# A change to a kernel

A Trainium2 kernel in raw Bass. Each change is traced through the code before it is run; then its result is given, and at the end why.

## The inputs

From the reference program:

~~~python
kernel_name = 'mk_lm_tower_d2_tok_ids512_r4_9b88ed'
~~~

The reference program's inputs, by name, type and shape:

~~~text
x: int32 [4, 512]
L0_tok_token_emb: float32 [128, 128]
L0_tok_time_lin_w: float32 [64]
L0_tok_time_lin_b: float32 [64]
L0_tok_time_w: float32 [64]
L0_tok_time_b: float32 [64]
L0_tok_vel_w1: float32 [64]
L0_tok_vel_b1: float32 [64]
L0_tok_vel_w2: float32 [128, 64]
L0_tok_vel_b2: float32 [128]
L0_tok_vel_ln_g: float32 [128]
L0_tok_vel_ln_b: float32 [128]
L0_tok_dur_lin_w: float32 [64]
L0_tok_dur_lin_b: float32 [64]
L0_tok_dur_w: float32 [64]
L0_tok_dur_b: float32 [64]
L0_attn_Wq: float32 [1024, 128]
L0_attn_Wk: float32 [1024, 128]
L0_attn_Wv: float32 [1024, 128]
L0_attn_Wu: float32 [128, 1024]
L0_ffn_gfc1_w: float32 [128, 128]
L0_ffn_gfc1_b: float32 [128]
L0_ffn_gfc2_w: float32 [8, 128]
L0_ffn_gfc2_b: float32 [8]
L0_ffn_W1: float32 [512, 128]
L0_ffn_b1: float32 [512]
L0_ffn_W2: float32 [128, 512]
L0_ffn_b2: float32 [128]
L0_ffn_ln_g: float32 [128]
L0_ffn_ln_b: float32 [128]
L0_ffn_tv_W1: float32 [8, 512, 128]
L0_ffn_tv_b1: float32 [8, 512]
L0_ffn_tv_W2: float32 [8, 128, 512]
L0_ffn_tv_b2: float32 [8, 128]
L0_ffn_tv_ln_g: float32 [8, 128]
L0_ffn_tv_ln_b: float32 [8, 128]
L1_attn_w_q: float32 [128, 512]
L1_attn_w_k: float32 [128, 512]
L1_attn_w_v: float32 [128, 512]
L1_attn_w_out: float32 [512, 128]
L1_attn_b_out: float32 [128]
L1_ffn_w1: float32 [64, 128, 256]
L1_ffn_b1: float32 [64, 256]
L1_ffn_w2: float32 [64, 256, 128]
L1_ffn_b2: float32 [64, 128]
L1_ffn_router_w: float32 [128, 64]
L1_ffn_router_b: float32 [64]
~~~

## The kernel

This version passes the check below. Parts that the changes do not touch are left out, as marked.

~~~python
import math
import concourse.bass as bass
from concourse import mybir
from contextlib import ExitStack
F32 = mybir.dt.float32
F32R = mybir.dt.float32r
BF16 = mybir.dt.bfloat16
I32 = mybir.dt.int32
ALU = mybir.AluOpType
ACT = mybir.ActivationFunctionType
AX = mybir.AxisListType
B, S, D = 4, 512, 128
T = B * S
NC = T // 512
H = 8
DH1 = 64
F0 = 512
E0 = 8
E, HF, TOPK = 64, 256, 42
DROP = E - TOPK
PADS = -DROP % 8
VC = 6
LN_EPS = 1e-5
LAG = 3
P0 = 4 * F0 // 2 + 5
C_ID, C_ONES, C_MASK = 0, 128, 256
C_IDX, C_POS, C_POW, C_INC, C_VN, C_TN = 384, 390, 392, 424, 456, 496
C_ALL = 498
R_LW, R_LB, R_W, R_B, R_B2, R_G, R_BETA, R_ALL = 0, 128, 256, 384, 512, 640, 768, 896
K_VW1, K_VB1, K_GB1, K_LNG, K_LNB, K_TVG, K_TVB, K_BOUT, K_ALL = 0, 1, 2, 3, 4, 5, 13, 21, 22
def vocabulary_tower(nc, tok, consts, rows, cols, emb, vel_w2t, a0, gfc1t, gfc2t, gfc2b, ffn, a1, rw, rb, ew, eb2,
                     comb_dram, out):
    ctx = ExitStack()
    with ctx:
        def sb(name, shape, dt):
            return ctx.enter_context(nc.sbuf_tensor(name, shape, dt))
        def sem(name):
            return ctx.enter_context(nc.semaphore(name))
        HT = sb("residual", [128, T], F32)
        XN = sb("normed", [128, T], F32)
        XHI = sb("normed_hi", [128, T], F32R)
        XLO = sb("normed_lo", [128, T], F32R)
        CS = sb("constants", [128, C_ALL], F32)
        RW_ = sb("row_params", [128, R_ALL], F32)
        CP = sb("col_params", [128, K_ALL], F32)
        V2T = sb("vel_w2t", [64, 128], F32)
        IDB = sb("ident_bf16", [128, 128], BF16)
        MKB = sb("mask_bf16", [128, 128], BF16)
        FA = sb("arena_f32", [128, 21568], F32)
        RA = sb("arena_f32r", [128, 17408], F32R)
        SM = sb("small", [128, 256], F32)
        def fa(at, n):
            return FA[:, at:at + n]
        def ra(at, n):
            return RA[:, at:at + n]
        ident = CS[:, C_ID:C_ID + 128]
        mean_w = CS[:, C_ONES:C_ONES + 128]
        mask = CS[:, C_MASK:C_MASK + 128]
        SQ = [fa(512 * i, 512) for i in range(2)]
        STD = [fa(1024 + 512 * i, 512) for i in range(2)]
        TOKI = fa(2048, 2048).bitcast(I32)
        TOKF = fa(4096, 2048)
        TAB = fa(19501, 768)
        PH = fa(20269, 384)
        KQ = fa(20653, 384)
        VE = fa(21037, 128)
        VH = fa(21165, 40)
        VSQ = fa(21205, 128)
        THI, TLO = ra(0, 768), ra(768, 768)
        OH = [ra(11264 + 2048 * i, 2048) for i in range(2)]
        PB = [fa(2048 + 2048 * i, 2048).rearrange("p (i t) -> p i t", i=4) for i in range(2)]
        WL = fa(6144, 4096).rearrange("p (w c) -> p w c", w=4)
        XTM = ra(0, 4096)
        MN = ra(4096, 4096)
        XTB = ra(8192, 1024)
        QHI = [ra(11264 + 1024 * i, 512) for i in range(2)]
        QLO = [ra(11776 + 1024 * i, 512) for i in range(2)]
        PTHI = [ra(13312 + 1024 * i, 512) for i in range(2)]
        PTLO = [ra(13824 + 1024 * i, 512) for i in range(2)]
        OHI = [ra(15360 + 1024 * i, 512) for i in range(2)]
        OLO = [ra(15872 + 1024 * i, 512) for i in range(2)]
        NMAX = SM[:, 0:8]
        DEN = SM[:, 8:16]
        RDEN = SM[:, 16:24]
        TV = fa(10240, 9 * P0).rearrange("p (e c) -> p e c", e=9)
        WM = [fa(2048 + P0 * i, P0) for i in range(2)]
        H1F = [fa(4106 + 512 * i, 512) for i in range(2)]
        RES = [fa(19501 + 512 * i, 512) for i in range(2)]
# ... lines 89 to 91 left out
        GMB = fa(20669, 128)
        G1HI, G1LO = ra(0, 128), ra(128, 128)
        WSP = [ra(11264 + 2048 * i, 2048) for i in range(2)]
        H1HI = [ra(15360 + 1024 * i, 512) for i in range(2)]
        H1LO = [ra(15872 + 1024 * i, 512) for i in range(2)]
        GS = SM[:, 24:28]
        G = SM[:, 32:64].rearrange("p (b e) -> p b e", b=B)
        LNG, LNB = SM[:, 64:65], SM[:, 65:66]
        WRAW = [fa(6144 + 514 * i, 514) for i in range(2)]
        HG = [fa(2048 + 1024 * i, 1024) for i in range(4)]
        CB = [fa(10240 + 2048 * i, 2048) for i in range(2)]
        CT = FA[0:E, 14336:14336 + T]
        LG = fa(16384, 1024).rearrange("p (c e) -> p c e", c=16)
        PR = fa(17408, 1024).rearrange("p (c e) -> p c e", c=16)
        CW = fa(18432, 1024).rearrange("p (c e) -> p c e", c=16)
        KP = fa(19456, 1024).rearrange("p (c e) -> p c e", c=16)
        LW = fa(20480, 16 * (E + PADS)).rearrange("p (c e) -> p c e", c=16)
        RWT = fa(9220, E)
        RBT = fa(9284, E)
        EB2 = FA[0:E, 9348:9348 + 128]
        HHI = [ra(1024 * i, 1024) for i in range(2)]
        HLO = [ra(2048 + 1024 * i, 1024) for i in range(2)]
        WHI = [ra(4096 + 1024 * i, 512) for i in range(2)]
        WLO = [ra(4608 + 1024 * i, 512) for i in range(2)]
        V8 = SM[:, 72:80]
        RS16 = SM[:, 80:96]
        MX16 = SM[:, 96:112]
        RP16 = SM[:, 112:128]
        D16 = SM[:, 128:144]
        EPS = SM[:, 144:145]
        ONE = CS[:, C_POW:C_POW + 1]
        TN = CS[:, C_TN:C_TN + 2]
        O1, O2, SEM_, SEMC = SM[:, 148:149], SM[:, 149:150], SM[:, 150:151], SM[:, 151:152]
        VM, VV, VS, VR = SM[:, 152:153], SM[:, 153:154], SM[:, 154:155], SM[:, 155:156]
        TVS, T8 = SM[:, 156:158], SM[:, 160:168]
        PS = ctx.enter_context(nc.psum_tensor("banks", [128, 8 * 512], F32))
        def bank(i, n=1):
            return PS[:, 512 * i:512 * (i + n)]
        ld = {k: sem("ld_" + k) for k in ("tok", "const", "rows", "a0", "a1", "ffn", "moe")}
        dve_seq = sem("dve_seq")
        names = """tok_split onehot onehot_used tab_phase tab_sin vel_gelu vel_e vel_sq vel_std emb_tab emb_mm emb_out
            bf_ready eps_ready
            ln_mean ln_xc ln_sq ln_var ln_std ln_out ln_src x_hi x_lo
            xt_mm xt_hi xt_lo mn_mm mn_hi mn_lo
            rden p_pool zero_banks xtb_hi xtb_lo q_mm q_hi q_lo s_mm nmax exp p_done pt_mm pt_hi pt_lo av o_hi o_lo y_mm y_add
            gate_w gate_mm gate_sum gate_bc gate_g gate_done mod w_hi w_lo h1_mm h1_act h1_hi h1_lo y0_mm res0 lnp
            ffn_out logit_mm router dist probs pair comb comb_t comb_s comb_out seed
            wsplit h_mm gelu scaled hh hl down final out_done""".split()
        s = {k: sem(k) for k in names}
        wld = [sem(f"ld_expert{i}") for i in range(2)]
        cbd = [sem(f"ld_comb{i}") for i in range(2)]
        block = ctx.enter_context(nc.Block())
        def three(pe, o, w_hi, w_lo, x_hi, x_lo, start, stop, **kw):
            pe.matmul(o, w_hi, x_hi, start=start, stop=False, **kw)
            pe.matmul(o, w_hi, x_lo, start=False, stop=False, **kw)
            return pe.matmul(o, w_lo, x_hi, start=False, stop=stop, **kw)
        def bchunk(t, c):
            return t[:, 512 * c:512 * (c + 1)]
        ORDER = [[3, 2, 1, 0], [0, 1, 2, 3]]
        SBANK = [0, 1, 2, 5]
        def seen(layer, c):
            return 128 * (c + 1) if layer == 0 else 512
        def first_query(layer, j):
            return 128 * j if layer == 0 else 0
        @block.sync
        def _(sp):
            sp.dma_start(TOKI, tok.partition_broadcast(128)).then_inc(ld["tok"], 16)
            sp.dma_start(CS[:, :], consts).then_inc(ld["const"], 16)
            sp.dma_start(CP[:, :], cols).then_inc(ld["rows"], 16)
            sp.dma_start(RW_[:, :], rows.partition_broadcast(128)).then_inc(ld["rows"], 16)
            sp.dma_start(TAB[:, 0:128], emb).then_inc(ld["rows"], 16)
            sp.dma_start(V2T[:, :], vel_w2t).then_inc(ld["rows"], 16)
            sp.dma_start(WL, a0).then_inc(ld["a0"], 16)
            sp.dma_start(TV, ffn.rearrange("e p c -> p e c")).then_inc(ld["ffn"], 16)
            sp.wait_ge(s["emb_out"], 4)
            sp.dma_start(GF1, gfc1t).then_inc(ld["ffn"], 16)
            sp.dma_start(GF2, gfc2t).then_inc(ld["ffn"], 16)
            sp.dma_start(GF2B, gfc2b.partition_broadcast(128)).then_inc(ld["ffn"], 16)
            sp.wait_ge(s["mn_lo"], H)
            sp.wait_ge(s["mn_hi"], H)
            sp.dma_start(WL[0:DH1], a1).then_inc(ld["a1"], 16)
            sp.wait_ge(s["mn_lo"], 2 * H)
            sp.wait_ge(s["mn_hi"], 2 * H)
            sp.dma_start(RWT, rw).then_inc(ld["moe"], 16)
            sp.dma_start(RBT, rb.partition_broadcast(128)).then_inc(ld["moe"], 16)
            sp.dma_start(EB2, eb2).then_inc(ld["moe"], 16)
            sp.wait_ge(s["comb_s"], 4)
            sp.dma_start(comb_dram, CT).then_inc(s["comb_out"], 16)
            sp.wait_ge(s["comb_out"], 16)
            def expert(e, i):
                if not isinstance(e, int):
                    sp.wait_ge(s["gelu"], 4 * (e - 1))
                sp.dma_start(WRAW[i], ew[bass.ds(e, 1), :, :].rearrange("o p c -> (o p) c")).then_inc(wld[i], 16)
                if not isinstance(e, int):
                    sp.wait_ge(s["scaled"], 4 * (e - 1))
                sp.dma_start(CB[i], comb_dram[bass.ds(e, 1), :].rearrange("o t -> (o t)").partition_broadcast(128))\
                    .then_inc(cbd[i], 16)
            expert(0, 0)
            expert(1, 1)
            with sp.Fori(1, E // 2) as pair:
                expert(2 * pair, 0)
                expert(2 * pair + 1, 1)
            sp.wait_ge(s["final"], NC)
            sp.dma_start(out, HT[:, :]).then_inc(s["out_done"], 16)
            sp.wait_ge(s["out_done"], 16)
        @block.gpsimd
        def _(pool):
            def split_x(norm, n):
                for c in range(NC):
                    pool.wait_ge(s["ln_out"], NC * norm + c + 1)
                    nc.gpsimd.tensor_copy(bchunk(XHI, c), bchunk(XN, c)).then_inc(s["x_hi"], 1)
                    pool.wait_ge(s["x_hi"], NC * n + c + 1)
                    nc.gpsimd.tensor_tensor(bchunk(XLO, c), bchunk(XN, c), bchunk(XHI, c).bitcast(F32), ALU.subtract)\
                        .then_inc(s["x_lo"], 1)
            def attention(layer):
                w = [seen(layer, c) for c in ORDER[layer]]
                with pool.Fori(0, B) as b:
                    for h in range(H):
                        for c in range(3):
                            i = h % 2
                            pool.wait_ge(s["rden"], 4 * (H * B * layer + H * b + h) + c + 1)
                            nc.gpsimd.tensor_tensor(PB[i][:, c, 0:w[c]], PB[i][:, c, 0:w[c]],
                                                    RDEN[:, 4 * i + c:4 * i + c + 1].to_broadcast([128, w[c]]),
                                                    ALU.mult).then_inc(s["p_pool"], 1)
            split_x(0, 0)
            attention(0)
            split_x(1, 1)
            for m in range(4 * B):
                pool.wait_ge(s["h1_act"], m + 1)
                if m >= 2:
                    pool.wait_ge(s["y0_mm"], m - 1)
                nc.gpsimd.tensor_copy(H1HI[m % 2], H1F[m % 2]).then_inc(s["h1_hi"], 1)
                pool.wait_ge(s["h1_hi"], m + 1)
                nc.gpsimd.tensor_tensor(H1LO[m % 2], H1F[m % 2], H1HI[m % 2].bitcast(F32), ALU.subtract)\
                    .then_inc(s["h1_lo"], 1)
            split_x(3, 2)
            attention(1)
            split_x(4, 3)
            def split_weights(e, i):
                pool.wait_ge(wld[i], 8 * (e - i) + 16)
                nc.gpsimd.tensor_tensor(WHI[i], WRAW[i][:, 0:512], ONE.to_broadcast([128, 512]), ALU.mult)\
                    .then_inc(s["pair"], 1)
                pool.wait_ge(s["pair"], e + 1)
                nc.gpsimd.tensor_tensor(WLO[i], WRAW[i][:, 0:512], WHI[i].bitcast(F32), ALU.subtract)\
                    .then_inc(s["wsplit"], 1)
            for e in range(2):
                split_weights(e, e)
            with pool.Fori(1, E // 2) as pair:
                for i in range(2):
                    pool.wait_ge(s["down"], 4 * (2 * pair + i) - 4)
                    split_weights(2 * pair + i, i)
        @block.scalar
        def _(act):
            A = nc.scalar.activation
# ... lines 246 to 250 left out
            tab = TAB.rearrange("p (k d) -> p k d", k=VC)
            A(tab[:, 1:5, 64:128], PH[:, 0:256].rearrange("p (k d) -> p k d", k=4), ACT.Sin).then_inc(s["tab_sin"], 1)
            A(tab[:, 5, :], PH[:, 256:384], ACT.Sin).then_inc(s["tab_sin"], 1)
            act.wait_ge(s["vel_sq"], 1)
            act.wait_ge(s["eps_ready"], 1)
            A(VS[0:40], VV[0:40], ACT.Sqrt, bias=EPS[0:40]).then_inc(s["vel_std"], 1)
            for c in range(NC):
                act.wait_ge(s["emb_mm"], c + 1)
                A(bchunk(HT, c), bank(c), ACT.Copy).then_inc(s["emb_out"], 1)
            def norm(n):
                def square(c):
                    g = NC * n + c
                    act.wait_ge(s["ln_xc"], g + 1)
                    if g >= 2:
                        act.wait_ge(s["ln_var"], g - 1)
                    A(SQ[c % 2], bchunk(XN, c), ACT.Square).then_inc(s["ln_sq"], 1)
                def root(c):
                    g = NC * n + c
                    act.wait_ge(s["ln_var"], g + 1)
                    if g >= 2:
                        act.wait_ge(s["ln_out"], g - 1)
                    A(STD[c % 2], bank(2 + c % 2), ACT.Sqrt, bias=EPS).then_inc(s["ln_std"], 1)
                square(0)
                for c in range(NC):
                    if c + 1 < NC:
                        square(c + 1)
                    root(c)
            def tokens_out(layer):
                for c in range(NC):
                    act.wait_ge(s["xt_mm"], NC * layer + c + 1)
                    A(XTM[:, 1024 * c:1024 * c + 512], bank(4 + c), ACT.Copy).then_inc(s["xt_hi"], 1)
            def head_matrices(layer):
                scale = 1 / math.sqrt(D) if layer == 0 else 1 / math.sqrt(DH1)
                for h in range(H):
                    act.wait_ge(s["mn_mm"], H * layer + h + 1)
                    A(MN[:, 512 * h:512 * h + 128], bank(h % 4)[:, 0:128], ACT.Copy, scale=scale)
                    A(MN[:, 512 * h + 256:512 * h + 384], bank(h % 4)[:, 128:256], ACT.Copy).then_inc(s["mn_hi"], 1)
            def attention(layer):
                w = [seen(layer, c) for c in ORDER[layer]]
                lo = [first_query(layer, j) for j in ORDER[layer]]
                def query(n, i):
                    act.wait_ge(s["q_mm"], n)
                    A(QHI[i], bank(0), ACT.Copy).then_inc(s["q_hi"], 1)
                query((H * B + 1) * layer + 1, 0)
                def step(b, h, first, second):
                    i, v = h % 2, H * b + h
                    one, two = H * B * layer + v, (H * B + 1) * layer + v
                    def part(j):
                        act.wait_ge(s["pt_mm"], 4 * two + j + 1)
                        if j >= 2:
                            act.wait_ge(s["av"], 4 * two + j - 1)
                        A(PTHI[j % 2][:, lo[j]:512], bank(3 + j % 2)[:, lo[j]:512], ACT.Copy).then_inc(s["pt_hi"], 1)
                    def exps(c):
                        act.wait_ge(s["nmax"], 4 * one + c + 1)
                        A(PB[i][:, c, 0:w[c]], bank(SBANK[c])[:, 0:w[c]], ACT.Exp, bias=NMAX[:, 4 * i + c:4 * i + c + 1],
                          accum_out=DEN[:, 4 * i + c:4 * i + c + 1]).then_inc(s["exp"], 1)
                    if second:
                        part(0)
                        part(1)
                    if first:
                        exps(0)
                        exps(1)
                    if second:
                        part(2)
                    if first:
                        exps(2)
                    if second:
                        part(3)
                    if first:
                        query(two + 2, 1 - i)
                        exps(3)
                    if second:
                        act.wait_ge(s["av"], 4 * two + 4)
                        A(OHI[1 - i], bank(6), ACT.Copy).then_inc(s["o_hi"], 1)
                    if first and h == 0:
                        A(XTB[:, 0:512], XTM.bitcast(F32)[:, bass.ds(1024 * b, 512)], ACT.Copy).then_inc(s["xtb_hi"], 1)
                with act.Fori(0, B) as b:
                    for h in range(H):
                        step(b, h, True, True)
                step(B, 0, False, True)
                step(B, 1, False, False)
            norm(0)
            head_matrices(0)
            tokens_out(0)
            attention(0)
            norm(1)
            act.wait_ge(ld["ffn"], 64)
            A(G1HI, GF1, ACT.Copy).then_inc(s["gate_w"], 1)
            for b in range(B):
                act.wait_ge(s["gate_mm"], b + 1)
                A(fa(512 * b, 512), bank(4 + b), ACT.Relu, bias=CP[:, K_GB1:K_GB1 + 1], accum_out=GS[:, b:b + 1])\
                    .then_inc(s["gate_sum"], 1)
            for b in range(B):
                act.wait_ge(s["mod"], b + 1)
                if b >= 2:
                    act.wait_ge(s["y0_mm"], 4 * (b - 1))
                A(WSP[b % 2][:, 0:1024], WM[b % 2][:, 0:1024], ACT.Copy).then_inc(s["w_hi"], 1)
                for j in range(4):
                    m = 4 * b + j
                    act.wait_ge(s["h1_mm"], m + 1)
                    if m >= 2:
                        act.wait_ge(s["h1_lo"], m - 1)
                    A(H1F[j % 2], bank(j % 2), ACT.Relu, bias=WM[b % 2][:, 1024 + j:1025 + j]).then_inc(s["h1_act"], 1)
            norm(2)
            norm(3)
            head_matrices(1)
            tokens_out(1)
            attention(1)
            norm(4)
            act.wait_ge(s["router"], 1)
            A(PR, LG, ACT.Exp).then_inc(s["dist"], 1)
            act.wait_ge(s["router"], 2)
            A(CW, PR, ACT.Exp).then_inc(s["dist"], 1)
            for c in range(NC):
                act.wait_ge(s["comb_t"], c + 1)
                A(CT[:, 512 * c:512 * (c + 1)], bank(c)[0:E], ACT.Copy).then_inc(s["comb_s"], 1)
            def hi_part(m, k):
                act.wait_ge(s["scaled"], m + 1)
                if not isinstance(m, int) or m >= 2:
                    act.wait_ge(s["down"], m - 1)
                A(HHI[k % 2], HG[k % 4], ACT.Copy).then_inc(s["hh"], 1)
            for k in range(4):
                act.wait_ge(s["h_mm"], k + 1)
# ... lines 374 to 377 left out
            def expert(e, i):
                for k in range(4):
                    m = 4 * e + k
                    act.wait_ge(s["h_mm"], m + 1)
                    act.wait_ge(s["hl"], m - 3)
                    g = A(HG[k % 4], bank(4 + 2 * (k % 2), 2), ACT.Gelu, bias=WRAW[i][:, 512 + k // 2:513 + k // 2])
                    g.then_inc(s["gelu"], 1)
                    hi_part(m - 1, k + 3)
# ... lines 386 to 391 left out
        def _(dve):
            V = nc.vector
            seq = [0]
            def link(ins):
                seq[0] += 1
                ins.then_inc(dve_seq, 1)
                dve.wait_ge(dve_seq, seq[0])
            V.memset(EPS, LN_EPS).then_inc(s["eps_ready"], 1)
            dve.wait_ge(ld["const"], 16)
            dve.wait_ge(ld["tok"], 16)
# ... lines 402 to 442 left out
            link(V.reduce_sum(VR[0:40], VSQ[0:40], AX.X))
            V.tensor_scalar(VV[0:40], VR[0:40], 1.0 / D, None, ALU.mult).then_inc(s["vel_sq"], 1)
            dve.wait_ge(s["vel_std"], 1)
            link(V.reciprocal(VS[0:40], VS[0:40]))
# ... lines 447 to 450 left out
            link(V.tensor_copy(THI, TAB))
            V.tensor_tensor(TLO, TAB, THI.bitcast(F32), ALU.subtract).then_inc(s["emb_tab"], 1)
            for k in range(VC):
                if k >= 2:
                    dve.wait_ge(s["onehot_used"], k - 1)
                V.tensor_scalar(OH[k % 2], TOKF, CS[:, C_IDX + k:C_IDX + k + 1], None, ALU.is_equal)\
                    .then_inc(s["onehot"], 1)
            def norm(n, src):
                def center(c):
                    g = NC * n + c
                    dve.wait_ge(s["ln_mean"], g + 1)
                    V.tensor_tensor(bchunk(XN, c), bchunk(src, c), bank(c % 2), ALU.subtract).then_inc(s["ln_xc"], 1)
                def scale(c):
                    g = NC * n + c
                    dve.wait_ge(s["ln_std"], g + 1)
                    link(V.reciprocal(STD[c % 2], STD[c % 2]))
                    V.tensor_tensor(bchunk(XN, c), bchunk(XN, c), STD[c % 2], ALU.mult).then_inc(s["ln_out"], 1)
                center(0)
                for c in range(NC):
                    if c + 1 < NC:
                        center(c + 1)
                    scale(c)
            def tokens_out(layer):
                for c in range(NC):
                    dve.wait_ge(s["xt_hi"], NC * layer + c + 1)
                    V.tensor_tensor(XTM[:, 1024 * c + 512:1024 * (c + 1)], bank(4 + c),
                                    XTM[:, 1024 * c:1024 * c + 512].bitcast(F32), ALU.subtract).then_inc(s["xt_lo"], 1)
            def head_matrices(layer):
                scale = 1 / math.sqrt(D) if layer == 0 else 1 / math.sqrt(DH1)
                for h in range(H):
                    dve.wait_ge(s["mn_hi"], H * layer + h + 1)
                    V.scalar_tensor_tensor(MN[:, 512 * h + 128:512 * h + 256], bank(h % 4)[:, 0:128], scale,
                                           MN[:, 512 * h:512 * h + 128].bitcast(F32), ALU.mult, ALU.subtract)
                    V.tensor_tensor(MN[:, 512 * h + 384:512 * h + 512], bank(h % 4)[:, 128:256],
                                    MN[:, 512 * h + 256:512 * h + 384].bitcast(F32), ALU.subtract)\
                        .then_inc(s["mn_lo"], 1)
            def attention(layer):
# ... lines 488 to 493 left out
                def query(n, i):
                    dve.wait_ge(s["q_hi"], n)
                    V.tensor_tensor(QLO[i], bank(0), QHI[i].bitcast(F32), ALU.subtract).then_inc(s["q_lo"], 1)
                query((H * B + 1) * layer + 1, 0)
                dve.wait_ge(s["zero_banks"], layer + 1)
                def step(b, h, first, second):
                    i, v = h % 2, H * b + h
                    one, two = H * B * layer + v, (H * B + 1) * layer + v
                    def part(j):
                        dve.wait_ge(s["pt_hi"], 4 * two + j + 1)
                        V.tensor_tensor(PTLO[j % 2][:, lo[j]:512], bank(3 + j % 2)[:, lo[j]:512],
                                        PTHI[j % 2][:, lo[j]:512].bitcast(F32), ALU.subtract).then_inc(s["pt_lo"], 1)
                    def top(c):
                        dve.wait_ge(s["s_mm"], 4 * one + c + 1)
                        V.tensor_reduce(NMAX[:, 4 * i + c:4 * i + c + 1], bank(SBANK[c])[:, 0:w[c]], AX.X, ALU.max,
                                        negate=True).then_inc(s["nmax"], 1)
                    def over(c):
                        col = slice(4 * i + c, 4 * i + c + 1)
                        dve.wait_ge(s["exp"], 4 * one + c + 1)
                        V.reciprocal(RDEN[:, col], DEN[:, col]).then_inc(s["rden"], 1)
                    if first:
                        top(0)
                    dve.wait_ge(s["o_hi"], (H * B + 2) * layer + v + 1)
                    V.tensor_tensor(OLO[i], bank(6), OHI[i].bitcast(F32), ALU.subtract).then_inc(s["o_lo"], 1)
                    if first:
                        top(1)
                    if second:
                        part(0)
                        part(1)
                    if h == 1:
                        at = bass.ds(512 * ((b + B - 1) % B), 512) if not isinstance(b, int) else slice(1536, 2048)
                        dve.wait_ge(s["y_mm"], (B + 1) * layer + b + 1)
                        V.tensor_tensor(HT[:, at], bank(7), HT[:, at], ALU.add).then_inc(s["y_add"], 1)
                    if first:
                        over(0)
                        top(2)
                        over(1)
                    if second:
                        part(2)
                    if first:
                        over(2)
                    if second:
                        part(3)
                    if first:
                        query(two + 2, 1 - i)
                        top(3)
                        over(3)
                        dve.wait_ge(s["rden"], 4 * one + 4)
                        V.tensor_scalar(PB[i][:, 3, 0:w[3]], PB[i][:, 3, 0:w[3]], RDEN[:, 4 * i + 3:4 * i + 4], None,
                                        ALU.mult).then_inc(s["p_done"], 1)
                    if first and h == 0:
                        dve.wait_ge(s["av"], 4 * two + 4)
                        V.tensor_copy(XTB[:, 512:1024], XTM.bitcast(F32)[:, bass.ds(1024 * b + 512, 512)])\
                            .then_inc(s["xtb_lo"], 1)
# ... lines 548 to 556 left out
            norm(1, HT)
            dve.wait_ge(s["gate_w"], 1)
            V.tensor_tensor(G1LO, GF1, G1HI.bitcast(F32), ALU.subtract).then_inc(s["gate_w"], 1)
            for b in range(B):
                dve.wait_ge(s["gate_sum"], b + 1)
                if b:
                    dve.wait_ge(s["gate_g"], b)
                V.tensor_scalar(GMB, GS[:, b:b + 1].to_broadcast([128, 128]), 1.0 / S, None, ALU.mult)\
                    .then_inc(s["gate_bc"], 1)
                dve.wait_ge(s["gate_g"], b + 1)
                link(V.tensor_tensor(G[:, b, :], bank(0)[:, 8 * b:8 * b + 8], GF2B, ALU.add))
            for col, base, o in ((K_TVG, K_LNG, LNG), (K_TVB, K_LNB, LNB)):
# ... lines 569 to 571 left out
            def modulate(b):
                if b >= 2:
                    dve.wait_ge(s["res0"], b - 1)
                    dve.wait_ge(s["h1_act"], 4 * (b - 1))
                for e in range(E0):
                    ins = V.scalar_tensor_tensor(WM[b % 2], TV[:, 1 + e, :], G[:, b, e:e + 1],
                                                 TV[:, 0, :] if e == 0 else WM[b % 2], ALU.mult, ALU.add)
                    if e < E0 - 1:
                        link(ins)
                ins.then_inc(s["mod"], 1)
            def finish(b):
                dve.wait_ge(s["y0_mm"], 4 * (b + 1))
                V.scalar_tensor_tensor(bchunk(XN, b), bank(2 + b % 2), WM[b % 2][:, 1028:1029], bchunk(XN, b),
                                       ALU.add, ALU.add).then_inc(s["res0"], 1)
            for b in range(B):
                modulate(b)
                dve.wait_ge(s["w_hi"], b + 1)
                V.tensor_tensor(WSP[b % 2][:, 1024:2048], WM[b % 2][:, 0:1024], WSP[b % 2][:, 0:1024].bitcast(F32),
                                ALU.subtract).then_inc(s["w_lo"], 1)
                if b >= 1:
                    finish(b - 1)
            finish(B - 1)
            norm(2, XN)
            for c in range(NC):
                dve.wait_ge(s["ln_out"], NC * 2 + c + 1)
                link(V.tensor_scalar(bchunk(XN, c), bchunk(XN, c), LNG, LNB, ALU.mult, ALU.add))
                ins = V.tensor_tensor(bchunk(HT, c), bchunk(HT, c), bchunk(XN, c), ALU.add)
                ins.then_inc(s["ffn_out"], 1)
            norm(3, HT)
            head_matrices(1)
# ... lines 602 to 604 left out
            for c in range(NC):
                V.tensor_scalar(bchunk(HT, c), bchunk(HT, c), CP[:, K_BOUT:K_BOUT + 1], None, ALU.add)\
                    .then_inc(s["ln_src"], 1)
            norm(4, HT)
            dve.wait_ge(s["logit_mm"], 1)
            dve.wait_ge(ld["moe"], 48)
            def over(x):
                return x.unsqueeze(2).to_broadcast([128, 16, E])
# ... lines 613 to 616 left out
            link(V.tensor_tensor(LG, LG, over(MX16), ALU.subtract))
            V.tensor_scalar(LG, LG, -87.33654, None, ALU.max).then_inc(s["router"], 1)
            dve.wait_ge(s["router"], 1)
            link(V.tensor_scalar(LW[:, :, 0:E], LG, -1.0, None, ALU.mult))
# ... lines 621 to 628 left out
            link(V.tensor_reduce(MX16, PR, AX.X, ALU.max))
            V.tensor_tensor(PR, PR, over(MX16), ALU.subtract).then_inc(s["router"], 1)
            link(V.tensor_scalar(KP, LW[:, :, 0:E], 0.0, None, ALU.is_ge))
            dve.wait_ge(s["dist"], 2)
            link(V.tensor_tensor(CW, CW, KP, ALU.mult))
            link(V.reduce_sum(D16, CW, AX.X))
            link(V.reciprocal(D16, D16))
            V.tensor_tensor(CW, CW, over(D16), ALU.mult).then_inc(s["comb"], 1)
            def lo_part(m, k):
                dve.wait_ge(s["hh"], m + 1)
                V.tensor_tensor(HLO[k % 2], HG[k % 4], HHI[k % 2].bitcast(F32), ALU.subtract).then_inc(s["hl"], 1)
            def weigh(m, k, i):
                dve.wait_ge(s["gelu"], m + 1)
                V.tensor_tensor(HG[k % 4], HG[k % 4], CB[i][:, 1024 * (k % 2):1024 * (k % 2) + 1024], ALU.mult)\
                    .then_inc(s["scaled"], 1)
            def expert(e, i, first=False):
                for k in range(4):
                    m = 4 * e + k
                    if k == 0:
                        dve.wait_ge(cbd[i], 8 * (e - i) + 16)
                    weigh(m, k, i)
                    if not (first and k == 0):
                        lo_part(m - 1, k + 3)
# ... lines 652 to 658 left out
            for c in range(NC):
                V.tensor_tensor(bchunk(HT, c), bchunk(HT, c), bank(c), ALU.add).then_inc(s["final"], 1)
        @block.tensor
        def _(pe):
            pe.wait_ge(ld["rows"], 64)
            pe.wait_ge(s["vel_gelu"], 1)
            pe.matmul(bank(7)[0:40, 0:128], VH[0:64], V2T[:, :], start=True, stop=True).then_inc(s["vel_e"], 1)
            pe.wait_ge(s["emb_tab"], 1)
            for k in range(VC):
                pe.wait_ge(s["onehot"], k + 1)
                for c in range(NC):
                    o = bank(c)
                    pe.matmul(o, THI[:, 128 * k:128 * (k + 1)], bchunk(OH[k % 2], c), start=(k == 0), stop=False)
                    ins = pe.matmul(o, TLO[:, 128 * k:128 * (k + 1)], bchunk(OH[k % 2], c), start=False,
                                    stop=(k == VC - 1))
                    if k == VC - 1:
                        ins.then_inc(s["emb_mm"], 1)
                if k < VC - 1:
                    ins.then_inc(s["onehot_used"], 1)
            def norm(n, src, ready):
                def mean(c):
                    g = NC * n + c
                    ready(c)
                    if c >= 2:
                        pe.wait_ge(s["ln_xc"], g - 1)
                    pe.matmul(bank(c % 2), mean_w, bchunk(src, c), start=True, stop=True).then_inc(s["ln_mean"], 1)
                def var(c):
                    g = NC * n + c
                    pe.wait_ge(s["ln_sq"], g + 1)
                    if g >= 2:
                        pe.wait_ge(s["ln_std"], g - 1)
                    pe.matmul(bank(2 + c % 2), mean_w, SQ[c % 2], start=True, stop=True).then_inc(s["ln_var"], 1)
                mean(0)
                for c in range(NC):
                    if c + 1 < NC:
                        mean(c + 1)
                    var(c)
            def tokens_out(layer):
                n = 0 if layer == 0 else 3
                for c in range(NC):
                    pe.wait_ge(s["ln_out"], NC * n + c + 1)
                    for j in range(4):
                        ins = pe.transpose(bank(4 + c)[:, 128 * j:128 * (j + 1)],
                                           XN[:, 512 * c + 128 * j:512 * c + 128 * (j + 1)], ident)
                    ins.then_inc(s["xt_mm"], 1)
            def head_matrices(layer):
                k = 128 if layer == 0 else DH1
                pe.wait_ge(ld["a0" if layer == 0 else "a1"], 16)
                pe.wait_ge(s["ln_std"], NC * (1 if layer == 0 else 4))
                for h in range(H):
                    if h >= 4:
                        pe.wait_ge(s["mn_lo"], H * layer + h - 3)
                    hs = slice(128 * h, 128 * (h + 1))
                    pe.matmul(bank(h % 4)[:, 0:128], WL[0:k, 0, hs], WL[0:k, 1, hs], start=True, stop=True)
                    pe.matmul(bank(h % 4)[:, 128:256], WL[0:k, 2, hs], WL[0:k, 3, hs], start=True, stop=True)\
                        .then_inc(s["mn_mm"], 1)
            def attention(layer):
                pe.wait_ge(s["x_lo"], NC * (1 if layer == 0 else 3))
                pe.wait_ge(s["mn_lo"], H * (layer + 1))
                pe.wait_ge(s["xt_lo"], NC * (layer + 1))
                def query(b, h):
                    m = MN[:, 512 * h:512 * h + 256]
                    at = bass.ds(512 * b, 512)
                    three(pe, bank(0), m[:, 0:128], m[:, 128:256], XHI[:, at], XLO[:, at], True, True)\
                        .then_inc(s["q_mm"], 1)
                query(0, 0)
                pe.wait_ge(s["p_done"], (H * B + 1) * layer + 1)
                pe.matmul(bank(7), XTB[:, 0:128], XTB[:, 0:512], start=True, stop=False, skip_group_check=True)
                pe.matmul(bank(6), XTB[:, 0:128], XTB[:, 0:512], start=True, stop=True).then_inc(s["zero_banks"], 1)
                def step(b, h, first, second):
                    i, v = h % 2, H * b + h
                    one, two = H * B * layer + v, (H * B + 1) * layer + v
                    def turn(k):
# ... lines 732 to 740 left out
                        for c in range(j if layer == 0 else 0, 4):
                            ins = pe.transpose(bank(3 + k % 2)[:, 128 * c:128 * (c + 1)],
                                               PB[1 - i][:, ORDER[layer].index(c), 128 * j:128 * (j + 1)], ident)
                        ins.then_inc(s["pt_mm"], 1)
                    def scores(k):
                        c = ORDER[layer][k]
# ... lines 747 to 761 left out
                        pe.matmul(o, QHI[i][:, qs], xl, start=False, stop=False)
                        pe.matmul(o, QLO[i][:, qs], xh, start=False, stop=True).then_inc(s["s_mm"], 1)
                    def mix(k):
                        j = ORDER[layer][k]
# ... lines 766 to 776 left out
                    def project():
                        g = (h - 2) % H
                        pe.wait_ge(s["o_lo"], (H * B + 2) * layer + v + 1)
                        if g == 0:
                            pe.wait_ge(s["y_add"], (B + 1) * layer + b + 1)
                        n = MN[:, 512 * g + 256:512 * g + 512]
                        ins = three(pe, bank(7), n[:, 0:128], n[:, 128:256], OHI[i], OLO[i], g == 0, g == H - 1,
                                    skip_group_check=True)
                        if g == H - 1:
                            ins.then_inc(s["y_mm"], 1)
                    if first:
                        scores(0)
# ... lines 789 to 811 left out
                step(B, 1, False, False)
            norm(0, HT, lambda c: pe.wait_ge(s["emb_out"], NC))
            head_matrices(0)
            tokens_out(0)
            attention(0)
            norm(1, HT, lambda c: pe.wait_ge(s["y_add"], B + 1))
            pe.wait_ge(s["x_lo"], 2 * NC)
            pe.wait_ge(s["gate_w"], 2)
            for b in range(B):
                three(pe, bank(4 + b), G1HI, G1LO, bchunk(XHI, b), bchunk(XLO, b), True, True).then_inc(s["gate_mm"], 1)
            for b in range(B):
                pe.wait_ge(s["gate_bc"], b + 1)
                pe.matmul(bank(0)[:, 8 * b:8 * b + 8], GMB, GF2, start=True, stop=True).then_inc(s["gate_g"], 1)
            def up(m):
                b, j = m // 4, m % 4
                if j == 0:
                    pe.wait_ge(s["w_lo"], b + 1)
                if m >= 2:
                    pe.wait_ge(s["h1_act"], m - 1)
                w = WSP[b % 2]
                three(pe, bank(m % 2), w[:, 128 * j:128 * (j + 1)], w[:, 1024 + 128 * j:1024 + 128 * (j + 1)],
                      bchunk(XHI, b), bchunk(XLO, b), True, True).then_inc(s["h1_mm"], 1)
            def down0(m):
                b, j = m // 4, m % 4
                if j == 0 and b >= 2:
                    pe.wait_ge(s["res0"], b - 1)
                pe.wait_ge(s["h1_lo"], m + 1)
                w = WSP[b % 2]
                three(pe, bank(2 + b % 2), w[:, 512 + 128 * j:512 + 128 * (j + 1)],
                      w[:, 1536 + 128 * j:1536 + 128 * (j + 1)], H1HI[m % 2], H1LO[m % 2], j == 0, j == 3)\
                    .then_inc(s["y0_mm"], 1)
            for m in range(4 * B + 2):
                if m < 4 * B:
                    up(m)
                if m >= 2:
                    down0(m - 2)
            norm(2, XN, lambda c: pe.wait_ge(s["res0"], B))
            norm(3, HT, lambda c: pe.wait_ge(s["ffn_out"], c + 1))
            head_matrices(1)
            tokens_out(1)
            attention(1)
            norm(4, HT, lambda c: pe.wait_ge(s["ln_src"], c + 1))
            pe.wait_ge(ld["moe"], 48)
            pe.wait_ge(s["ln_out"], 5 * NC)
            for c in range(16):
                ins = pe.matmul(PS[:, 2048 + E * c:2048 + E * (c + 1)], XN[:, 128 * c:128 * (c + 1)], RWT, start=True,
                                stop=True)
            ins.then_inc(s["logit_mm"], 1)
            pe.wait_ge(s["comb"], 1)
            for c in range(NC):
                for j in range(4):
                    ins = pe.transpose(bank(c)[0:E, 128 * j:128 * (j + 1)], CW[:, 4 * c + j, :], ident)
                ins.then_inc(s["comb_t"], 1)
            pe.wait_ge(s["comb_s"], NC)
            for c in range(NC):
                pe.matmul(bank(c), EB2, CT[:, 512 * c:512 * (c + 1)], start=True, stop=False, skip_group_check=True)
            pe.wait_ge(s["x_lo"], 4 * NC)
            def rise(m, k, i):
                if not isinstance(m, int) or m >= 2:
                    pe.wait_ge(s["gelu"], m - 1)
                f = slice(128 * (k // 2), 128 * (k // 2 + 1))
                for j in range(2):
                    c = 2 * (k % 2) + j
                    ins = three(pe, bank(4 + 2 * (k % 2) + j), WHI[i][:, f], WLO[i][:, f], bchunk(XHI, c), bchunk(XLO, c),
                                True, True)
                ins.then_inc(s["h_mm"], 1)
            def fall(m, k, i, last=False):
                pe.wait_ge(s["hl"], m + 1)
                f = slice(256 + 128 * (k // 2), 256 + 128 * (k // 2 + 1))
                for j in range(2):
                    c = 2 * (k % 2) + j
                    h = slice(512 * j, 512 * (j + 1))
                    ins = three(pe, bank(c), WHI[i][:, f], WLO[i][:, f], HHI[k % 2][:, h], HLO[k % 2][:, h], False, last,
                                skip_group_check=True)
                ins.then_inc(s["down"], 1)
            def expert(e, i):
                pe.wait_ge(s["wsplit"], e + 1)
                for k in range(4):
                    rise(4 * e + k, k, i)
                    if not (isinstance(e, int) and e == 0 and k < LAG):
                        fall(4 * e + k - LAG, (k - LAG) % 4, i if k >= LAG else 1 - i)
# ... lines 893 to 899 left out
def kernel(**inputs):
# ... lines 901 to 931 left out
    def by_head(w, n):
        return w.reshape(H, n, -1).transpose(1, 0, 2).reshape(n, -1)
# ... lines 934 to 937 left out
    def modulated(w1, w2, b1, b2):
        return np.concatenate([w1.T, w2.T.reshape(4, 128, D).transpose(1, 0, 2).reshape(128, -1),
                               b1.reshape(4, 128).T, b2[:, None]], 1)
# ... lines 941 to 954 left out
    args = [nc.dram_tensor("in_" + k, v.shape, mybir.dt.from_np(v.dtype), kind="ExternalInput").ap()
            for k, v in given.items()]
    comb = nc.dram_tensor("comb", (E, T), F32, kind="Internal").ap()
    out = nc.dram_tensor("out", (D, T), F32, kind="ExternalOutput").ap()
# ... lines 959 to 962 left out
~~~

## The check

Each version is built for the chip and then run in the instruction-level simulator with its race detector on. The run must end, and the outputs must be finite and agree with the reference within bounds. A version can fail by a data race, a semaphore race, a deadlock, NaN or inf, wrong values, a read of memory that it has not written, or a refusal by the build. The simulator fills memory that was never written with NaN and refuses most reads of bytes that still belong to an earlier tile.

## Change 1, to the kernel above

~~~diff
--- before.py
+++ after.py
@@ -56,8 +56,7 @@
         ident = CS[:, C_ID:C_ID + 128]
         mean_w = CS[:, C_ONES:C_ONES + 128]
         mask = CS[:, C_MASK:C_MASK + 128]
-        SQ = [fa(512 * i, 512) for i in range(2)]
-        STD = [fa(1024 + 512 * i, 512) for i in range(2)]
+        SQ = [fa(512 * i, 512) for i in range(NC)]
         TOKI = fa(2048, 2048).bitcast(I32)
         TOKF = fa(4096, 2048)
         TAB = fa(19501, 768)
@@ -123,6 +122,7 @@
         TN = CS[:, C_TN:C_TN + 2]
         O1, O2, SEM_, SEMC = SM[:, 148:149], SM[:, 149:150], SM[:, 150:151], SM[:, 151:152]
         VM, VV, VS, VR = SM[:, 152:153], SM[:, 153:154], SM[:, 154:155], SM[:, 155:156]
+        RSTD = SM[:, 168:184]
         TVS, T8 = SM[:, 156:158], SM[:, 160:168]
         PS = ctx.enter_context(nc.psum_tensor("banks", [128, 8 * 512], F32))
         def bank(i, n=1):
@@ -131,10 +131,10 @@
         dve_seq = sem("dve_seq")
         names = """tok_split onehot onehot_used tab_phase tab_sin vel_gelu vel_e vel_sq vel_std emb_tab emb_mm emb_out
             bf_ready eps_ready
-            ln_mean ln_xc ln_sq ln_var ln_std ln_out ln_src x_hi x_lo
+            ln_mean ln_xc ln_sq ln_var ln_std ln_rstd ln_bc ln_out ln_src x_hi x_lo
             xt_mm xt_hi xt_lo mn_mm mn_hi mn_lo
             rden p_pool zero_banks xtb_hi xtb_lo q_mm q_hi q_lo s_mm nmax exp p_done pt_mm pt_hi pt_lo av o_hi o_lo y_mm y_add
-            gate_w gate_mm gate_sum gate_bc gate_g gate_done mod w_hi w_lo h1_mm h1_act h1_hi h1_lo y0_mm res0 lnp
+            gate_w gate_mm gate_sum gate_bc gate_g gate_done mod w_hi w_lo h1_mm h1_act h1_lo y0_mm res0 lnp
             ffn_out logit_mm router dist probs pair comb comb_t comb_s comb_out seed
             wsplit h_mm gelu scaled hh hl down final out_done""".split()
         s = {k: sem(k) for k in names}
@@ -196,10 +196,8 @@
             sp.wait_ge(s["out_done"], 16)
         @block.gpsimd
         def _(pool):
-            def split_x(norm, n):
+            def split_x(n):
                 for c in range(NC):
-                    pool.wait_ge(s["ln_out"], NC * norm + c + 1)
-                    nc.gpsimd.tensor_copy(bchunk(XHI, c), bchunk(XN, c)).then_inc(s["x_hi"], 1)
                     pool.wait_ge(s["x_hi"], NC * n + c + 1)
                     nc.gpsimd.tensor_tensor(bchunk(XLO, c), bchunk(XN, c), bchunk(XHI, c).bitcast(F32), ALU.subtract)\
                         .then_inc(s["x_lo"], 1)
@@ -213,20 +211,16 @@
                             nc.gpsimd.tensor_tensor(PB[i][:, c, 0:w[c]], PB[i][:, c, 0:w[c]],
                                                     RDEN[:, 4 * i + c:4 * i + c + 1].to_broadcast([128, w[c]]),
                                                     ALU.mult).then_inc(s["p_pool"], 1)
-            split_x(0, 0)
+            split_x(0)
             attention(0)
-            split_x(1, 1)
+            split_x(1)
             for m in range(4 * B):
                 pool.wait_ge(s["h1_act"], m + 1)
-                if m >= 2:
-                    pool.wait_ge(s["y0_mm"], m - 1)
-                nc.gpsimd.tensor_copy(H1HI[m % 2], H1F[m % 2]).then_inc(s["h1_hi"], 1)
-                pool.wait_ge(s["h1_hi"], m + 1)
                 nc.gpsimd.tensor_tensor(H1LO[m % 2], H1F[m % 2], H1HI[m % 2].bitcast(F32), ALU.subtract)\
                     .then_inc(s["h1_lo"], 1)
-            split_x(3, 2)
+            split_x(2)
             attention(1)
-            split_x(4, 3)
+            split_x(3)
             def split_weights(e, i):
                 pool.wait_ge(wld[i], 8 * (e - i) + 16)
                 nc.gpsimd.tensor_tensor(WHI[i], WRAW[i][:, 0:512], ONE.to_broadcast([128, 512]), ALU.mult)\
@@ -257,24 +251,23 @@
             for c in range(NC):
                 act.wait_ge(s["emb_mm"], c + 1)
                 A(bchunk(HT, c), bank(c), ACT.Copy).then_inc(s["emb_out"], 1)
-            def norm(n):
+            def norm(n, split=None):
                 def square(c):
-                    g = NC * n + c
-                    act.wait_ge(s["ln_xc"], g + 1)
-                    if g >= 2:
-                        act.wait_ge(s["ln_var"], g - 1)
-                    A(SQ[c % 2], bchunk(XN, c), ACT.Square).then_inc(s["ln_sq"], 1)
+                    act.wait_ge(s["ln_xc"], NC * n + c + 1)
+                    A(SQ[c], bchunk(XN, c), ACT.Square).then_inc(s["ln_sq"], 1)
                 def root(c):
-                    g = NC * n + c
-                    act.wait_ge(s["ln_var"], g + 1)
-                    if g >= 2:
-                        act.wait_ge(s["ln_out"], g - 1)
-                    A(STD[c % 2], bank(2 + c % 2), ACT.Sqrt, bias=EPS).then_inc(s["ln_std"], 1)
-                square(0)
+                    act.wait_ge(s["ln_var"], NC * n + c + 1)
+                    A(RSTD[:, 4 * c:4 * c + 4], bank(4 + c)[:, 0:4], ACT.Sqrt, bias=EPS)\
+                        .then_inc(s["ln_std"], 1)
                 for c in range(NC):
-                    if c + 1 < NC:
-                        square(c + 1)
-                    root(c)
+                    square(c)
+                    if c >= 1:
+                        root(c - 1)
+                root(NC - 1)
+                if split is not None:
+                    for c in range(NC):
+                        act.wait_ge(s["ln_out"], NC * n + c + 1)
+                        A(bchunk(XHI, c), bchunk(XN, c), ACT.Copy).then_inc(s["x_hi"], 1)
             def tokens_out(layer):
                 for c in range(NC):
                     act.wait_ge(s["xt_mm"], NC * layer + c + 1)
@@ -329,11 +322,11 @@
                         step(b, h, True, True)
                 step(B, 0, False, True)
                 step(B, 1, False, False)
-            norm(0)
+            norm(0, 0)
             head_matrices(0)
             tokens_out(0)
             attention(0)
-            norm(1)
+            norm(1, 1)
             act.wait_ge(ld["ffn"], 64)
             A(G1HI, GF1, ACT.Copy).then_inc(s["gate_w"], 1)
             for b in range(B):
@@ -350,13 +343,16 @@
                     act.wait_ge(s["h1_mm"], m + 1)
                     if m >= 2:
                         act.wait_ge(s["h1_lo"], m - 1)
-                    A(H1F[j % 2], bank(j % 2), ACT.Relu, bias=WM[b % 2][:, 1024 + j:1025 + j]).then_inc(s["h1_act"], 1)
+                        act.wait_ge(s["y0_mm"], m - 1)
+                    b1 = WM[b % 2][:, 1024 + j:1025 + j]
+                    A(H1F[j % 2], bank(j % 2), ACT.Relu, bias=b1)
+                    A(H1HI[j % 2], bank(j % 2), ACT.Relu, bias=b1).then_inc(s["h1_act"], 1)
             norm(2)
-            norm(3)
+            norm(3, 2)
             head_matrices(1)
             tokens_out(1)
             attention(1)
-            norm(4)
+            norm(4, 3)
             act.wait_ge(s["router"], 1)
             A(PR, LG, ACT.Exp).then_inc(s["dist"], 1)
             act.wait_ge(s["router"], 2)
@@ -457,18 +453,20 @@
                     .then_inc(s["onehot"], 1)
             def norm(n, src):
                 def center(c):
-                    g = NC * n + c
-                    dve.wait_ge(s["ln_mean"], g + 1)
-                    V.tensor_tensor(bchunk(XN, c), bchunk(src, c), bank(c % 2), ALU.subtract).then_inc(s["ln_xc"], 1)
+                    dve.wait_ge(s["ln_mean"], NC * n + c + 1)
+                    V.tensor_tensor(bchunk(XN, c), bchunk(src, c), bank(c), ALU.subtract).then_inc(s["ln_xc"], 1)
+                def invert(c):
+                    dve.wait_ge(s["ln_std"], NC * n + c + 1)
+                    V.reciprocal(RSTD[:, 4 * c:4 * c + 4], RSTD[:, 4 * c:4 * c + 4]).then_inc(s["ln_rstd"], 1)
                 def scale(c):
-                    g = NC * n + c
-                    dve.wait_ge(s["ln_std"], g + 1)
-                    link(V.reciprocal(STD[c % 2], STD[c % 2]))
-                    V.tensor_tensor(bchunk(XN, c), bchunk(XN, c), STD[c % 2], ALU.mult).then_inc(s["ln_out"], 1)
-                center(0)
+                    dve.wait_ge(s["ln_bc"], NC * n + c + 1)
+                    V.tensor_tensor(bchunk(XN, c), bchunk(XN, c), bank(c), ALU.mult).then_inc(s["ln_out"], 1)
+                for c in range(NC):
+                    center(c)
+                invert(0)
                 for c in range(NC):
                     if c + 1 < NC:
-                        center(c + 1)
+                        invert(c + 1)
                     scale(c)
             def tokens_out(layer):
                 for c in range(NC):
@@ -676,23 +674,27 @@
                 if k < VC - 1:
                     ins.then_inc(s["onehot_used"], 1)
             def norm(n, src, ready):
-                def mean(c):
-                    g = NC * n + c
+                def var(c):
+                    pe.wait_ge(s["ln_sq"], NC * n + c + 1)
+                    for j in range(4):
+                        ins = pe.matmul(bank(4 + c)[:, j:j + 1], SQ[c][:, 128 * j:128 * (j + 1)], mean_w[:, 0:1],
+                                        start=True, stop=True)
+                    ins.then_inc(s["ln_var"], 1)
+                def spread(c):
+                    pe.wait_ge(s["ln_rstd"], NC * n + c + 1)
+                    for j in range(4):
+                        ins = pe.matmul(bank(c)[:, 128 * j:128 * (j + 1)],
+                                        RSTD[:, 4 * c + j:4 * c + j + 1].to_broadcast([128, 128]), ident, start=True,
+                                        stop=True)
+                    ins.then_inc(s["ln_bc"], 1)
+                for c in range(NC):
                     ready(c)
-                    if c >= 2:
-                        pe.wait_ge(s["ln_xc"], g - 1)
-                    pe.matmul(bank(c % 2), mean_w, bchunk(src, c), start=True, stop=True).then_inc(s["ln_mean"], 1)
-                def var(c):
-                    g = NC * n + c
-                    pe.wait_ge(s["ln_sq"], g + 1)
-                    if g >= 2:
-                        pe.wait_ge(s["ln_std"], g - 1)
-                    pe.matmul(bank(2 + c % 2), mean_w, SQ[c % 2], start=True, stop=True).then_inc(s["ln_var"], 1)
-                mean(0)
+                    pe.matmul(bank(c), mean_w, bchunk(src, c), start=True, stop=True).then_inc(s["ln_mean"], 1)
                 for c in range(NC):
-                    if c + 1 < NC:
-                        mean(c + 1)
                     var(c)
+                    if c >= 1:
+                        spread(c - 1)
+                spread(NC - 1)
             def tokens_out(layer):
                 n = 0 if layer == 0 else 3
                 for c in range(NC):
@@ -704,7 +706,7 @@
             def head_matrices(layer):
                 k = 128 if layer == 0 else DH1
                 pe.wait_ge(ld["a0" if layer == 0 else "a1"], 16)
-                pe.wait_ge(s["ln_std"], NC * (1 if layer == 0 else 4))
+                pe.wait_ge(s["ln_out"], NC * (1 if layer == 0 else 4))
                 for h in range(H):
                     if h >= 4:
                         pe.wait_ge(s["mn_lo"], H * layer + h - 3)
~~~

### Trace

**1. Inventory, in the diff's order.**
- Views: `SQ` becomes four slots, FA 0..2047, and `STD` (FA 1024..2047) goes.
- `RSTD` is added at SM 168..183.
- Semaphores: `ln_rstd` and `ln_bc` come in, `h1_hi` goes.
- Pool `split_x`: loses its `XHI` copy and its `ln_out` wait.
- Pool H1 loop: loses the `H1HI` copy and the `y0_mm` wait.
- Scalar `norm`: four squares, roots on `bank(4 + c)[:, 0:4]`, optional `XHI` copies. Calls pass 0, 1, none, 2, 3.
- Scalar H1 loop: writes `H1F` and `H1HI`, with an added `y0_mm` wait.
- Vector `norm`: four centers on bank c, in-place `invert`, `scale` from bank c.
- Tensor `norm`: means in banks 0..3, variance columns in banks 4..7, `spread` back into banks 0..3.
- Tensor `head_matrices`: waits on `ln_out` instead of `ln_std`.

**2. Space.** SQ slot 3 ends at 2047; `TOKI`, `PB` and `WM` start at 2048. `RSTD` starts at 168 and `T8` ends at 167; no printed SM view goes beyond. The gate's `fa(512 * b, 512)` overlaps all four SQ slots. Can it overwrite a square still being read? It waits on `gate_mm`, issued by the tensor queue after all of norm(1)'s `var` matmuls, and matmuls complete in program order (the Trainium skill, TensorE page). Closed.

**3. Arithmetic and shapes.** `var`: stationary SQ[c] block [128, 128 tokens], moving `mean_w[:, 0:1]`, output [128 tokens, 1]. Four columns give token 128j+p on partition p, column j. Root and reciprocal act on [128, 4]. `spread`: stationary is column 4c+j repeated over 128 columns, moving `ident`, so out[m, n] = sum over k of rstd[k]·ident[k, n] = rstd[n]. Column 128j+n of bank c then holds the reciprocal deviation of its own token on every partition. The values are those of the old full-width form up to fp32 rounding.

Operands: all F32, one bank per output, stationary free size 128. The zero step lies in the free dimension; dim 0 still steps one row. The Trainium skill states no ban on a zero step in a stationary operand. Vector `scale` has a single PSUM input, and the scalar root reads PSUM and writes SBUF.

**4. Written bits.** Each small matmul has `start=True, stop=True`. Does j=3 destroy columns 0..2? The PSUM page says `first_mm` clears bits and not data, and no group here continues. The root reads columns 0..3 only, all written. Bank 7's long group ends at `g == H - 1` before norms 1 and 4.

**5. Norm run by hand, n=0.**
- Tensor: mean0..3, var0, var1, spread0, var2, spread1, var3, spread2, spread3.
- Scalar: sq0, sq1, root0, sq2, root1, sq3, root2, root3.
- Vector: center0..3, inv0, inv1, scale0, inv2, scale1, inv3, scale2, scale3.

Var1 needs sq1, which needs only center1. Spread0 needs `ln_rstd` 1, hence root0, hence `ln_var` 1; root0 follows sq1, already free. Inv1 needs root1, behind sq2, behind center2, which precedes every invert. Spread3 needs inv3, root3, var3, sq3. No cycle. For n=4 the last waits are 20 on each counter, and each gains four per norm.

**6. Hazards inside a norm.** Does spread0 overwrite bank 0 while center0 reads? It waits for `ln_rstd` 1, raised after the centers on the strictly ordered vector queue. Does `scale` overwrite `XN` while a square reads? `ln_bc` follows `ln_rstd`, `ln_std`, `ln_var`, `ln_sq`. The same chain orders center's write before `scale`'s read on the vector engine. `invert` waits on `ln_std`. Next norm's root rewrites `RSTD` after a newer `ln_var`, behind all old spreads. SQ reuse waits on a newer `ln_xc`, hence a newer mean behind the old vars.

**7. Banks across phases.**
- Norm(0): `ready` waits `emb_out` 4, so banks 0..3 are read out. Bank 7's `vel_e` read lies in omitted lines and is not judged.
- Norm(1): means now reach banks 2 and 3 at once. `ready` wants `y_add` B+1. The vector engine raises the last in `step(B, 1, False, False)`, after the last `part(3)` and `OLO` read. Those waited on `pt_hi` and `o_hi`, and `over(3)` waited on the last `exp`. Banks 0..6 are free.
- Norm(2): `res0` 4 follows the last `y0_mm`, which follows `h1_lo`, then `h1_act`, so banks 0..3 are free. The gate's reads of 4..7 precede on scalar and reach `gate_sum`.
- Norm(3): mean c waits `ffn_out` c+1, after every norm(2) `scale`.
- Norm(4): `ln_src` follows attention on vector.
- After a norm: `head_matrices` writes banks 0..3 behind `ln_out` 4 or 16, covering the scales. The old `ln_std` wait would not have. `tokens_out` writes 4..7 later still. Gate matmuls wait for `x_lo` 8, implying `ln_out` 8; the logits wait for `ln_out` 20.

**8. The XHI move.** Scalar raises `x_hi` four times in norms 0, 1, 3, 4, totals 4, 8, 12, 16. `norm(0, 0)` does split, since the test is `split is not None`. Pool waits NC·n+c+1 for n=0..3, matching. Pool's dropped `ln_out` wait is implied by `x_hi`. Old XHI and XLO readers on tensor precede the newer means, hence the newer `ln_out`. Later XN writers: `finish` waits on `y0_mm`, behind `x_lo` 8. Norm(4) centers come after attention(1), behind `x_lo` 12. Scalar's copies wait only on vector scales, whose spreads need nothing after root3, so `head_matrices` on scalar is merely later.

**9. The H1 move.** For m=2 scalar waits `h1_mm` 3, `h1_lo` 1, `y0_mm` 1. Down0(0) raises the last after reading H1HI[0] and H1LO[0], so both may be rewritten. Pool's lost wait is inherited through `h1_act` 3. Is H1F complete when pool sees `h1_act`, raised only by the second activation? The scalar queue is strict FIFO (PSUM page), and that increment comes on completion of the later one.

Could the wait lock? Tensor trip 2 issues up(2) on `h1_act` 1, then down0(0) on `h1_lo` 1; both come from m=0. At m=10 `y0_mm` 9 needs down0(8), which wants `res0` 1, raised by finish(0) before modulate(2). At m=12, modulate(3) wants `res0` 2 from finish(1), needing down0(7) at trip 9, after up(9) with `w_lo` 3, present. The last, m=15, wants `y0_mm` 14, down0(13) at trip 15, with `h1_lo` 14. Closed.

**10. Leftovers.** Printed lines contain no remaining use of `STD` or `h1_hi`. Net semaphores grow by one. The partly omitted attention code is untouched.

**11. Weighing.** No fault found. The riskiest new access is `spread` writing banks that `center` read and `head_matrices` reuses; `pe.wait_ge(s["ln_rstd"], NC * n + c + 1)` and the new `ln_out` wait close it. What remains is the zero-step stationary operand at the build. The forecast is a pass.

Verdict before the run: it passes the check (chance of passing: 88 in 100).

### Result

The version passed the check.

## Why change 1 passed

A near version failed with a data race:

~~~text
PsumBankConflict: PSUM bank conflict (core 0): Activation READ(banks) and the earlier PE WRITE(banks) both use PSUM bank 7, partitions 0-31, and nothing orders them: the earlier instruction is PE instruction #61 and engine Activation is only synchronized with PE instructions through #57.
Prior Instruction I-3177 :  PE Matmult out=[dt.float32@banks_set+3591:[[4096, 128], [1, 1]]] in=[dt.float32@constants_set+128:[[498, 128], [1, 1]], dt.float32@arena_f32_set+896:[[21568, 128], [1, 128]]] start_tensor_calc=True stop_tensor_calc=True tile_size=(128, 128) tile_position=(0, 0)  update:S[ln_var]++1
[cut]
~~~

From that version to this one:

~~~diff
--- before.py
+++ after.py
@@ -258,5 +258,5 @@
                 def root(c):
                     act.wait_ge(s["ln_var"], NC * n + c + 1)
-                    A(RSTD[:, 4 * c:4 * c + 4], bank(7)[:, 4 * c:4 * c + 4], ACT.Sqrt, bias=EPS)\
+                    A(RSTD[:, 4 * c:4 * c + 4], bank(4 + c)[:, 0:4], ACT.Sqrt, bias=EPS)\
                         .then_inc(s["ln_std"], 1)
                 for c in range(NC):
@@ -678,5 +678,5 @@
                     pe.wait_ge(s["ln_sq"], NC * n + c + 1)
                     for j in range(4):
-                        ins = pe.matmul(bank(7)[:, 4 * c + j:4 * c + j + 1], SQ[c][:, 128 * j:128 * (j + 1)], mean_w[:, 0:1],
+                        ins = pe.matmul(bank(4 + c)[:, j:j + 1], SQ[c][:, 128 * j:128 * (j + 1)], mean_w[:, 0:1],
                                         start=True, stop=True)
                     ins.then_inc(s["ln_var"], 1)
~~~

The tightest place is between `root(c)` on the scalar engine and `var(c + 1)` on the tensor engine. After `var(c)` raises `ln_var`, the tensor queue may issue `var(c + 1)` once `ln_sq` reaches c+2 and, for c >= 1, `spread(c - 1)` has been issued. `square(c + 1)` raises that just before `root(c)` in the scalar queue, so no semaphore keeps the two apart. What keeps them apart is the bank: the matmul writes `bank(4 + c)[:, j:j + 1]` and the root reads `bank(4 + c)[:, 0:4]`, so chunk c+1 is in another bank.

The near version put every chunk in `bank(7)`. Its message shows this: output offset 3591 is 7·512 + 7, and input offset 896 is 512 + 384. That is `var(1)`, j=3, writing column 7. The scalar engine was synchronized only through PE #57, four matmuls before #61. The cut message does not name the reader; it is likely `root(0)`, which reads columns 0..3. Disjoint columns do not help: the PSUM page of the Trainium skill says that two engines in one bank and quadrant at once collide whatever the address, and the message names only bank 7 and partitions 0-31, not the columns.

Reuse of banks 0..3 is held by the chain `ln_xc`, `ln_sq`, `ln_var`, `ln_std`, `ln_rstd` before `spread`, and by `head_matrices` waiting on `ln_out`. The chip was not run.

The trace in hindsight. The forecast was right. The trace is incomplete, though: step 5 lists `var1` and `root0`, yet neither it nor step 6 asks whether they can overlap in one bank, which is the conflict the near version met. Step 1 notes "roots on `bank(4 + c)[:, 0:4]`" without using it as the protection. Step 11 ranks `spread` as the riskiest access instead; its chain does hold. Step 7's account of banks freed after attention rests partly on left-out lines. The result settles, for build and simulator, the zero-step stationary operand left open in step 11, and reports no conflict for the early bank 7 read that step 7 did not judge.

To carry over. When per-chunk PSUM results are narrowed to a few columns, check whether the next chunk's matmul can run while another engine reads the previous chunk. If no semaphore orders them, they need different banks (or quadrants), because disjoint columns of one bank still collide.
